# A change to a kernel

A Trainium2 kernel in Tile for eight cores. Each change is traced through the code before it is run; then its result is given, and at the end why.

## The inputs

From the reference program:

~~~python
kernel_name = 'mk_adj_resnorm_d1_adj_r2_8c29f2'
_drawn_inputs = setup_float32
def setup_float32(seed: int=0):
    np.random.seed(seed)
    _w = jnp.asarray
    def _rec_inputs():
        import jax
        import jax.numpy as jnp
        _gk = jax.random.key(0)
        x = -0.000929 + 1 * jax.random.normal(jax.random.fold_in(_gk, 1), (1354, 128), jnp.float32)
        _a = jax.random.bernoulli(jax.random.fold_in(_gk, 2), 0.00295421, (1354, 1354))
        _af = _a.astype(jnp.float32)
        adj = _af
        return (x, adj)
    x, adj = _rec_inputs()
    def _L0_gnn_setup():
        import jax, jax.numpy as jnp
        import numpy as np
        N = 4096
        F_IN = 128
        FILTERS = 128
        EDGE_PROB = 0.004
        key = jax.random.key(0)
        k_x, k_a, k_w1, k_w2, k_w3 = jax.random.split(key, 5)
        x = jax.random.normal(k_x, (N, F_IN), dtype=jnp.float32)
        A = (jax.random.uniform(k_a, (N, N)) < EDGE_PROB).astype(jnp.float32)
        scale = 1.0 / np.sqrt(F_IN)
        W1 = jax.random.normal(k_w1, (F_IN, FILTERS), dtype=jnp.float32) * scale
        W2 = jax.random.normal(k_w2, (F_IN, FILTERS), dtype=jnp.float32) * scale
        W3 = jax.random.normal(k_w3, (F_IN, FILTERS), dtype=jnp.float32) * scale
        return {'x': x, 'A': A, 'W1': W1, 'W2': W2, 'W3': W3}
    _L0_gnn_all = _L0_gnn_setup()
    _L0_gnn_in = {k: v for k, v in _L0_gnn_all.items() if k in ('W1', 'W2', 'W3')}
    del _L0_gnn_all
    return {'x': x, 'adj': adj, 'L0_gnn_W1': _L0_gnn_in['W1'], 'L0_gnn_W2': _L0_gnn_in['W2'], 'L0_gnn_W3': _L0_gnn_in['W3']}
def setup_float32(seed=0):
    import zlib
    import numpy as np
    out = dict(_drawn_inputs(seed))
    spreads = {}
    factors = {}
    for name, (base, spread) in spreads.items():
        noise = np.random.default_rng([zlib.crc32(name.encode()), seed]).standard_normal(out[name].shape)
        drawn = base * np.exp(spread * noise) if base else spread * noise
        out[name] = jnp.asarray(drawn.astype(out[name].dtype))
    for name, factor in factors.items():
        out[name] = (out[name] * factor).astype(out[name].dtype)
    return out
def setup_inputs():
    return {k: jnp.asarray(v).astype(jnp.bfloat16) for k, v in setup_float32(0).items()}
~~~

## The kernel

This version passes the check below.

~~~python
import concourse.bass as bass
from concourse import mybir
N, F, C = 1354, 128, 8
J = (6, 5)
Q = (15, 16)
R = (Q[0] * J[0], Q[1] * J[1])
CUT = (3, 2)
START = (0, N - C * R[1])
K = (START[1] // J[0], C * Q[1])
OFF = (0, 128)
W = 256
H = (0, 64, F)
BF = mybir.dt.bfloat16
FP = mybir.dt.float32
PSUM = bass.MemoryType.PSUM
GROUPS = [list(range(C))]
LOCAL = 8
def input_shard_spec():
    return {}
def kernel(tc, ins, outs):
    nc = tc.nc
    x, adj = ins["x"], ins["adj"]
    w = [ins["L0_gnn_W%d" % i] for i in (1, 2, 3)]
    out = outs[0]
    ACT = mybir.ActivationFunctionType
    ALU = mybir.AluOpType
    EN = mybir.EngineType
    AX = mybir.AxisListType
    def rows(src, c):
        return src[START[c]:START[c] + C * R[c], :]
    with (
        tc.sbuf_pool(name="sb", bufs=1) as sb,
        tc.tile_pool(name="pa", bufs=1, space=PSUM) as pa,
    ):
        wz = sb.tile([128, 512], BF, name="wz")
        ar = [sb.tile([R[t], N], BF, name="ar%d" % t) for t in range(2)]
        xs = [sb.tile([C * Q[c], J[c], F], BF, name="xs%d" % c) for c in range(2)]
        sel = [sb.tile([C * Q[c], Q[c]], BF, name="sel%d" % c) for c in range(2)]
        wt = [sb.tile([F, F], BF, name="w%d" % i) for i in range(3)]
        wc = [sb.tile([F, F], BF, name="wc%d" % i) for i in range(3)]
        at = [sb.tile([128, J[c], W], BF, name="at%d" % c) for c in range(2)]
        xt = [sb.tile([F, 128], BF, name="xt%d" % t) for t in range(2)]
        yp = [[sb.tile([R[t], H[h + 1] - H[h]], BF, name="yp%d_%d" % (t, h)) for h in range(2)] for t in range(2)]
        gp = [[sb.tile([C * Q[t], J[t], H[h + 1] - H[h]], BF, name="gp%d_%d" % (t, h)) for h in range(2)]
              for t in range(2)]
        gat = [[[sb.tile([C * Q[t], J[t], H[h + 1] - H[h]], BF, name="g%d_%d_%d" % (s, t, h)) for h in range(2)]
                for t in range(2)] for s in range(2)]
        y = [[[sb.tile([R[t], H[h + 1] - H[h]], BF, name="y%d_%d_%d" % (s, t, h)) for h in range(2)]
              for t in range(2)] for s in range(2)]
        yo = [sb.tile([R[t], F], BF, name="yo%d" % t) for t in range(2)]
        part = [[(0, CUT[t]), (CUT[t], J[t])] for t in range(2)]
        go = [[sb.tile([C * Q[t], b - a, F], BF, name="go%d_%d" % (t, a)) for a, b in part[t]] for t in range(2)]
        def tiles(src, c):
            return rows(src, c).rearrange("(m k) f -> m k f", k=J[c])
        nc.scalar.dma_start(out=xs[0][:], in_=tiles(x, 0))
        nc.scalar.dma_start(out=xs[1][:], in_=tiles(x, 1))
        nc.scalar.dma_start(out=wt[2][:], in_=w[2][:, :])
        pid = nc.sync.partition_id()
        base = [nc.s_assert_within(pid * R[t], 0, (C - 1) * R[t]) for t in range(2)]
        def own(src, t):
            return rows(src, t)[bass.ds(base[t], R[t]), :]
        cut = 128 * J[0]
        nc.sync.dma_start(out=ar[0][:, 0:cut], in_=own(adj, 0)[:, 0:cut])
        nc.sync.dma_start(out=ar[0][:, cut:N], in_=own(adj, 0)[:, cut:N])
        nc.sync.dma_start(out=ar[1][:], in_=own(adj, 1))
        ident = sb.tile([128, 128], BF, name="ident")
        nc.gpsimd.memset(ident[:], 0.0)
        masked = nc.gpsimd.affine_select(
            out=ident[:], in_=ident[:], compare_op=ALU.not_equal, fill=1.0, base=0,
            pattern=[[-1, 128]], channel_multiplier=1)
        pads = []
        for t in range(2):
            for u in range(2):
                pads.append(nc.gpsimd.memset(at[t][:, :, OFF[u] + R[u] - R[u] % 2:OFF[u] + 128], 0.0))
            pads.append(nc.gpsimd.memset(xt[t][:, R[t] - R[t] % 2:128], 0.0))
        w2_load = nc.gpsimd.dma_start(out=wt[1][:], in_=w[1][:, :])
        w1_load = nc.gpsimd.dma_start(out=wt[0][:], in_=w[0][:, :])
        chain = [masked] + pads + [w2_load, w1_load]
        for sooner, later in zip(chain, chain[1:]):
            tc.add_manual_dep(later.ins, sooner.ins.name, mybir.DependencyInfo(
                mybir.DependencyClass.NoSync, mybir.DependencyReason.SCHED_ONLY), reason="needed in this order")
        ws = [sb.tile([F, 1], FP, name="ws%d" % i) for i in range(3)]
        def minus_mean(i):
            wj = sb.tile([F, F], BF, name="wj%d" % i)
            nc.vector.tensor_scalar(wj[:], wt[i][:], -1.0 / F, None, op0=ALU.mult, op1=ALU.add, accum_out=ws[i][:])
        def center(i):
            nc.vector.tensor_scalar(wc[i][:], wt[i][:], ws[i][:], 1.0 / 3, op0=ALU.add, op1=ALU.mult)
        pwarm = pa.tile([128, 512], FP, name="f")
        def warm(n, width=128):
            for _ in range(n):
                nc.tensor.matmul(pwarm[:, 0:width], wz[:, 0:128], wz[:, 0:width], start=True, stop=True)
        shares = [gp[t][h][:] for h in range(2) for t in range(2)]
        rounds = [[gat[s][t][h][:] for t in range(2) for h in range(2)] for s in range(2)]
        results = [g[:] for pieces in go for g in pieces]
        def collectives():
            with tc.collective(replica_groups=GROUPS, sems=LOCAL + 1, shared_outs=shares + rounds[0]) as cc:
                yield cc
            with tc.collective(replica_groups=GROUPS, sems=4, shared_outs=rounds[1], stream="round") as cc:
                yield cc
            with tc.collective(replica_groups=GROUPS, sems=5, shared_outs=results, stream="results") as cc:
                yield cc
        with tc.manual_schedule(engines={EN.PE, EN.DVE, EN.Activation}):
            blocks = collectives()
            opened = [next(blocks)]
            local = [opened[0], opened[0].sems[LOCAL]]
            def after(ins):
                tc.add_manual_dep(ins, trigger_of[0].name, mybir.DependencyInfo(
                    mybir.DependencyClass.NoSync, mybir.DependencyReason.SCHED_ONLY), reason="pieces leave in this order")
                trigger_of[0] = ins
            def enter():
                opened.append(next(blocks))
                for signal in opened[-1].barrier_signals:
                    after(signal)
            def entered():
                opened[-1].wait_entry_barrier(synchronizes=[])
                after(nc.cur_bb.bb.instructions[-1])
            def left():
                local[0].wait_inc(local[1], len(sources) * nc.gpsimd.remote_dma_broadcast_local_sem_inc,
                                  acquire_for_writing=sources, block_collective=True)
                sources.clear()
            def bcast(cc, sem, dst, src, pattern, final=False, **sizes):
                inc = cc.remote_dma_broadcast_einops(
                    dst, src, remote_sem=cc.sems[sem], local_sem=local[1], repeat=pattern, sizes=sizes)
                sources.append(src)
                trigger = cc.last_trigger
                if trigger_of:
                    after(trigger.ins)
                trigger_of[0] = trigger.ins
                wait = cc.wait_inc(cc.sems[sem], inc, acquire=[dst])
                tc.declare_no_dep(wait.ins, trigger.ins, reason="the arrival count covers the own rows")
                if final:
                    tc.add_manual_dep(wait.ins, trigger.ins.name, mybir.DependencyInfo(
                        mybir.DependencyClass.NoSync, mybir.DependencyReason.SCHED_ONLY), reason="the send comes first")
                return trigger
            sent = {}
            trigger_of = {}
            sources = []
            def arrived(reader, key):
                tc.declare_no_dep(reader.ins, sent[key].ins, reason="the arrival count covers the own rows")
            def send(s, t, h):
                sent[s, t, h] = bcast(opened[s], 4 * (1 - s) + 2 * t + h, gat[s][t][h][:], y[s][t][h][:],
                      "R (k q) f -> S (R q) k f", k=J[t])
            def columns(t, c, k):
                k0 = START[c] + k
                return ar[t][:, k0:k0 + 127 * J[c] + 1:J[c]]
            def turn(t, c, k0, k1, p, copy, between=()):
                n = R[t]
                order = ident[:n, :n].rearrange("p (q k) -> p k q", k=J[t])
                for k in range(k0, k1):
                    nc.tensor.transpose(p[:, k - k0, 0:n], columns(t, c, k), order)
                    for step in between:
                        step()
                    between = ()
                copy(at[c][:, k0:k1, OFF[t]:OFF[t] + n], p[:, 0:k1 - k0, 0:n])
            def bank(name):
                return pa.tile([128, 6, 128], BF, name=name)
            def own_features(t):
                p = pa.tile([128, J[t], Q[t]], FP, name="bc"[t])
                for k in range(J[t]):
                    nc.tensor.matmul(p[:, k, :], xs[t][:, k, :], sel[t][:], start=True, stop=True)
                copy = nc.vector.tensor_copy if t else nc.scalar.copy
                copy(xt[t][:, 0:R[t]].rearrange("f (k q) -> f k q", k=J[t]), p[:])
            def share(t, h):
                sent["p", t, h] = bcast(opened[0], 2 * h + t, gp[t][h][:], yp[t][h][:], "R (k q) f -> S (R q) k f", k=J[t])
            def third(t):
                p = pa.tile([128, F], FP, name="de"[t])
                if t == 0:
                    nc.tensor.matmul(p[:], xt[t][:], wt[2][:], start=True, stop=False)
                    nc.tensor.matmul(p[:], xt[t][:], low[:].to_broadcast([F, F]), start=False, stop=True)
                    for h in range(2):
                        nc.scalar.activation(yp[t][h][:], p[0:R[t], H[h]:H[h + 1]], ACT.Copy, scale=1.0 / 3)
                    share(0, 0)
                    return
                nc.tensor.matmul(p[:], xt[t][:], wc[2][:], start=True, stop=True)
                nc.scalar.copy(yp[t][0][:], p[0:R[t], H[0]:H[1]])
                share(1, 0)
                share(0, 1)
                def rest():
                    nc.vector.tensor_copy(yp[t][1][:], p[0:R[t], H[1]:H[2]])
                    share(1, 1)
                return rest
            def product(s, p, order, done, open_groups):
                for c, h, t, *ks in order:
                    f = slice(H[h], H[h + 1])
                    if c == 3:
                        nc.tensor.matmul(p(t, h), xt[t][:], wc[1][:, f], start=False, stop=False)
                        continue
                    for k in range(*(ks or (J[c],))):
                        if s == 0:
                            g, key = gp[c][h][0:K[c], k, :], ("p", c, h)
                        else:
                            g, key = gat[s - 1][c][h][0:K[c], k, :], (s - 1, c, h)
                        mm = nc.tensor.matmul(p(t, h), at[c][0:K[c], k, OFF[t]:OFF[t] + 128], g,
                                              start=not open_groups and c == 0 and k == 0,
                                              stop=(c == 1 and (s < 2 or h == 1) and k == J[c] - 1))
                        arrived(mm, key)
                    if c == 1 and k == J[c] - 1:
                        done(t, h)
            def piece(s, p):
                def leave(t, h):
                    nc.scalar.copy(y[s][t][h][:], p[h][t][0:R[t], :])
                    send(s, t, h)
                    if s == 0 and (t, h) == (0, 0):
                        enter()
                    if s == 0 and (t, h) == (1, 1):
                        entered()
                return leave
            nc.vector.memset(wz[:], 0.0)
            vid = nc.vector.partition_id()
            junk = sb.tile([128, 1], FP, name="junk")
            nc.vector.memset(junk[:], 1.0)
            nc.scalar.activation(junk[:], junk[:], ACT.Abs_reciprocal_sqrt)
            for c in range(2):
                first = nc.s_assert_within(vid * Q[c], 0, (C - 1) * Q[c])
                nc.vector.tensor_copy(sel[c][:], ident[0:C * Q[c], bass.ds(first, Q[c])])
            level = sb.tile([128, 128], BF, name="level")
            nc.vector.tensor_scalar(level[:], ident[:], -1.0 / F, None, op0=ALU.add)
            low = sb.tile([F, 1], BF, name="low")
            least = sb.tile([F, F], BF, name="least")
            nc.vector.tensor_scalar(least[:], wt[2][:], -1.0 / F, None, op0=ALU.mult, op1=ALU.add, accum_out=low[:])
            warm(5, 512)
            own_features(0)
            warm(1, 512)
            nc.vector.tensor_copy(ws[2][:], low[:])
            own_features(1)
            center(2)
            third(0)
            pf = [pa.tile([128, F], FP, name="gh"[t]) for t in range(2)]
            def residual(t):
                nc.tensor.matmul(pf[t][:], xt[t][:], level[:], start=True, stop=False)
            dve, act = nc.vector.tensor_copy, nc.scalar.copy
            turn(0, 0, 0, 3, bank("a"), dve)
            later = []
            turn(0, 0, 3, 6, bank("b"), act, between=[lambda: later.append(third(1))])
            later[0]()
            turn(0, 1, 0, 3, bank("c"), act)
            minus_mean(1)
            turn(0, 1, 3, 5, bank("f"), dve)
            for h in range(2):
                f = slice(H[h], H[h + 1])
                after(nc.gpsimd.tensor_scalar(wc[1][:, f], wt[1][:, f], ws[1][:], 1.0 / 3, op0=ALU.add, op1=ALU.mult).ins)
            turn(1, 0, 0, 3, bank("d"), dve)
            turn(1, 0, 3, 6, bank("e"), act)
            turn(1, 1, 0, 3, bank("a"), dve)
            turn(1, 1, 3, 5, bank("b"), act)
            minus_mean(0)
            center(0)
            p1 = [[pa.tile([128, H[h + 1] - H[h]], FP, name=n) for n in names] for h, names in enumerate(("cd", "fe"))]
            product(0, lambda t, h: p1[h][t][:],
                    [(0, 0, 0), (1, 0, 0, 0, 4), (3, 0, 0), (1, 0, 0, 4, 5), (0, 0, 1), (3, 0, 1), (1, 0, 1),
                     (0, 1, 0), (3, 1, 0), (1, 1, 0), (0, 1, 1), (3, 1, 1), (1, 1, 1)], piece(0, p1), False)
            p2 = [[pa.tile([128, H[h + 1] - H[h]], FP, name=n) for n in names] for h, names in enumerate(("ab", "cd"))]
            for h in range(2):
                for t in range(2):
                    nc.tensor.matmul(p2[h][t][:], xt[t][:], wc[0][:, H[h]:H[h + 1]],
                                     start=True, stop=False)
            product(1, lambda t, h: p2[h][t][:],
                    [(0, 0, 0), (0, 0, 1, 0, 5), (1, 0, 0), (0, 0, 1, 5, 6), (1, 0, 1),
                     (0, 1, 0), (0, 1, 1, 0, 4), (1, 1, 0), (0, 1, 1, 4, 6), (1, 1, 1)], piece(1, p2), True)
            left()
            enter()
            local[:] = [opened[2], opened[2].sems[4]]
            entered()
            residual(0)
            residual(1)
            def finish(t, h):
                if h == 0:
                    return
                n = R[t]
                sq = sb.tile([n, F], BF, name="sq%d" % t)
                ss = sb.tile([n, 1], FP, name="ss%d" % t)
                nc.scalar.activation(sq[:], pf[t][0:n, :], ACT.Square, scale=F ** -0.5, accum_out=ss[:])
                nc.scalar.activation(ss[:], ss[:], ACT.Abs_reciprocal_sqrt, bias=1e-5)
                nc.vector.tensor_tensor(yo[t][0:n, :], pf[t][0:n, :], ss[:].to_broadcast([n, F]), op=ALU.mult)
                for i, (a, b) in enumerate(part[t]):
                    sent[t, i] = bcast(opened[2], 2 * t + i, go[t][i][:], yo[t][a * Q[t]:b * Q[t], :], "R (k q) f -> S (R q) k f", final=True, k=b - a)
            product(2, lambda t, h: pf[t][:, H[h]:H[h + 1]],
                    [(0, 0, 0), (0, 0, 1), (1, 0, 1), (1, 0, 0, 0, 4),
                     (0, 1, 1), (1, 0, 0, 4, 5), (1, 1, 1), (0, 1, 0), (1, 1, 0)], finish, True)
            for c, i, queue in ((1, 0, nc.gpsimd), (1, 1, nc.sync), (0, 0, nc.gpsimd), (0, 1, nc.sync)):
                a, b = part[c][i]
                dst = out[START[c]:START[c] + K[c] * J[c], :].rearrange("(m k) f -> m k f", k=J[c])[:, a:b, :]
                store = queue.dma_start(out=dst, in_=go[c][i][0:K[c]])
                tc.declare_no_dep(store.ins, sent[c, i].ins, reason="the arrival count covers the own rows")
                tc.add_manual_dep(store.ins, sent[0, 1].ins.name, mybir.DependencyInfo(
                    mybir.DependencyClass.NoSync, mybir.DependencyReason.SCHED_ONLY), reason="the sends come first")
            left()
            next(blocks, None)
~~~

## The check

Each version is built for the chip and then run in the instruction-level simulator with its race detector on. The run must end, and the outputs must be finite and agree with the reference within bounds. A version can fail by a data race, a semaphore race, a deadlock, NaN or inf, wrong values, a read of memory that it has not written, or a refusal by the build. The simulator fills memory that was never written with NaN and refuses most reads of bytes that still belong to an earlier tile. Tile gives a tile its slot at its first write; tiles of one tag take their slots in the order in which the code first writes them, while other ready work may be reordered; a deadlock over slots is found when the kernel is built.

## Change 1, to the kernel above

~~~diff
--- before.py
+++ after.py
@@ -263,6 +263,9 @@
             entered()
             residual(0)
             residual(1)
+            spare = pa.tile([128, 512], FP, name="f")
+            for _ in range(6):
+                nc.tensor.matmul(spare[:, 0:64], wz[:, 0:128], wz[:, 0:64], start=True, stop=True)
             def finish(t, h):
                 if h == 0:
                     return
~~~

### Trace

1. The diff has one hunk, after `residual(1)` and before `def finish`.
 - `spare = pa.tile([128, 512], FP, name="f")`: a PSUM tile in pool `pa`, bufs=1, under the name "f".
 - Six matmuls into `spare[:, 0:64]`, stationary `wz[:, 0:128]`, moving `wz[:, 0:64]`, each with `start=True, stop=True`.
 - No semaphore, DMA, collective or SBUF tile is added.

2. Space. Names in `pa` act as slots: "a" to "h", one buffer each. `spare` takes 512 × 4 = 2048 bytes per partition, exactly one bank, and `pwarm` has the same shape under the same name. Eight names of one bank each are 8 × 2 KiB = 16 KiB before and after the edit, so no ninth bank is asked for.

3. Who else uses "f", in first-write order? `pwarm` (`warm(5, 512)`, `warm(1, 512)`); `bank("f")` in `turn(0, 1, 3, 5, bank("f"), dve)`; then p1 with names `("cd", "fe")`, where h=1, t=0 gives `p1[1][0]` = "f" and `p1[1][1]` = "e". p2 takes "ab" and "cd", and pf takes "g" and "h". So `spare` is the fourth tenant, and no later tile asks for "f".

4. Can the wait for the slot close a cycle? `spare` needs `p1[1][0]` released: its last reader is `nc.scalar.copy(y[s][t][h][:], p[h][t][0:R[t], :])` with s=0, t=0, h=1. That copy needs only the product(0) matmuls for (h=1, t=0), which stand earlier on PE; its destination is the single-use tile `y[0][0][1]`. The copy stands on Activation before the product(1) copies, and nothing before it on that queue needs a PE instruction after the residuals. In addition, product(1) on PE already reads `gat[0][0][1]`, which arrives only after this core's peers, itself included, have sent that piece. By the time PE reaches `spare` the copy has finished in practice, and Tile still emits the release wait. The cycle does not exist.

5. Could the first spare matmul meet the Activation read of bank f? The Trainium skill's PSUM page says two engines in one bank and quadrant collide with an error. The dependency on the release of `p1[1][0]` puts the write after that copy, and no other engine reads bank f afterwards. `spare` itself is never read.

6. Do the new `start=True` flags damage an open accumulation? At this point `residual(0)` and `residual(1)` have opened groups in `pf`, banks g and h, with `start=True, stop=False`, and product(2) continues them with `open_groups` True, so `start` is False there. The same page limits the clearing of a starting matmul to the one 2 KiB bank holding its output, over the quadrants written. The spare output is bank f, 128 partitions. Bits in g and h stay set, so product(2) adds onto the residual. The sums are unchanged.

7. Six writes to one region: trip 0, trip 3 and trip 5 each overwrite columns 0 to 63 of bank f. They are all on PE, and the Trainium skill states that matmuls start and complete in program order, with PSUM writes landing in issue order. No row tiles are mixed: every one uses K=128 from partition 0.

8. Operand legality: lhsT is [128, 128] BF, rhs [128, 64] BF, output [128, 64] FP in PSUM, 256 bytes at the bank's start. The contraction is over 128 partitions. N = 64 is below 512.

9. Is `wz` still valid? `nc.vector.memset(wz[:], 0.0)` writes all 512 columns before any warm matmul. The name "wz" is used by one tile in `sb`, so no later tile takes its slot, and the late reads extend its life without blocking anyone. The products are 0 × 0 = 0, so no NaN arises.

10. Neighbours. On PE, `residual(1)` precedes and `product(2, ...)` follows. The manual schedule keeps PE in the written order, and no tick count is hard-coded for PE. `entered()` and `left()` place waits for the collectives, and the `trigger_of` chain receives no new member, because the new code does not call `after`. Remote counts `sems[...]` are untouched.

11. Weighing: the riskiest access is the first write of `spare` into bank f after `p1[1][0]`. It is closed by the `nc.scalar.copy` of `p1[1][0]`, whose release Tile awaits and whose inputs all stand earlier on PE. No output depends on `spare`. The forecast is that the version passes.

Verdict before the run: it passes the check (chance of passing: 96 in 100).

### Result

The version passed the check.

## Why change 1 passed

A near version deadlocked:

~~~text
concourse.bass_interp.DeadlockException: Deadlock detected!
Tile f_249 (needed by I-250, InstMatmult from kernel.py::150) is waiting for a slot of tag 'f' (without tag= or offset=, a tile's tag is its name) of pool 'pa' (bufs=1); all of that tag's slots are held by f_171.
If the tiles on a line above must be live at the same time, raise bufs= for their tag or give some of them another tag.
Core 0, ins I-251, InstMatmult from kernel.py::150 deadlocked waiting for instruction I-250, InstMatmult from kernel.py::150 to start in instruction I-251
[cut]
~~~

From that version to this one:

~~~diff
--- before.py
+++ after.py
@@ -264,5 +264,7 @@
             residual(0)
             residual(1)
-            warm(6, 64)
+            spare = pa.tile([128, 512], FP, name="f")
+            for _ in range(6):
+                nc.tensor.matmul(spare[:, 0:64], wz[:, 0:128], wz[:, 0:64], start=True, stop=True)
             def finish(t, h):
                 if h == 0:
~~~

The place most likely to break is the slot of "f". Pool `pa` has `bufs=1`, and a tile takes its slot at its first write. The added line `spare = pa.tile([128, 512], FP, name="f")` makes a new tile, whose first write needs only the release of the previous holder, `p1[1][0]`. That tile's last reader is `nc.scalar.copy(y[s][t][h][:], p[h][t][0:R[t], :])` in the first product, whose inputs stand earlier on the tensor queue, so the release comes.

The near version had `warm(6, 64)` there, which writes the old tile `pwarm`. Those late writes keep `pwarm` live past `residual(1)`, while `bank("f")` in `turn(0, 1, 3, 5, bank("f"), dve)` must take the same slot earlier on the in-order tensor queue. The message fits: a matmul from one source line waits for a slot of tag 'f' in `pa`, "all of that tag's slots are held by f_171". The message gives line 150, which is `nc.tensor.transpose(p[:, k - k0, 0:n], columns(t, c, k), order)` in `turn`, and the only tile of "f" handed to `turn` is `bank("f")`, so that is f_249. The only tile of "f" first written before it is `pwarm`, so that is f_171. The slot rule is stated under the check, and the message agrees with it.

The writes also leave the open sums alone: by the Trainium skill's PSUM page a starting matmul clears bits only in its own bank, and `pf` lies in "g" and "h".

On a chip. No chip run of this version is shown, and a pass in the simulator leaves that open.

The trace in hindsight. The forecast was right. Steps 3 and 4 decided it: `spare` is the fourth tile of "f", nothing later asks for the name, and the holder before it is released by a copy that needs nothing behind `spare`. Step 6 settles the other real risk, the open groups in `pf`. Recounted: 512 × 4 = 2048 bytes, eight names, 16 KiB; 64 × 4 = 256 bytes.

Step 4's remark that the copy has finished "in practice" is not proof; the same step's release wait carries the order. The pass settles the doubts about a cycle, a collision and the sums in the simulator. The trace did not weigh what reusing `pwarm` would have done, which the near version shows.

To carry over. When filler matmuls are added late in a kernel whose PSUM names have one buffer, check whether they write a new tile of the name or an old one: a late write to the old tile holds the slot against every tenant written between.
